# A change to a kernel

A Trainium2 kernel in Tile. Each change is traced through the code before it is run; then its result is given, and at the end why.

## The inputs

The reference program's inputs, by name, type and shape:

~~~text
L0_attn_x: float32 [16, 512, 128]
L0_attn_Wq: float32 [128, 128]
L0_attn_bq: float32 [128]
L0_attn_Wk: float32 [128, 128]
L0_attn_bk: float32 [128]
L0_attn_Wv: float32 [128, 128]
L0_attn_bv: float32 [128]
L0_attn_Wo: float32 [128, 128]
L0_attn_bo: float32 [128]
L0_ffn_gate_w: float32 [8, 128]
L0_ffn_w1: float32 [8, 512, 128]
L0_ffn_w2: float32 [8, 128, 512]
L0_ffn_w3: float32 [8, 512, 128]
~~~

## The kernel

This version passes the check below. Parts that the changes do not touch are left out, as marked.

~~~python
import math
from contextlib import ExitStack
import concourse.bass as bass
import concourse.tile as tile
from concourse import mybir
from concourse._compat import with_exitstack
from concourse.masks import make_identity
F32 = mybir.dt.float32
F32R = mybir.dt.float32r
BF16 = mybir.dt.bfloat16
AF = mybir.ActivationFunctionType
ALU = mybir.AluOpType
AX = mybir.AxisListType
P = 128
NHEADS = 16
DK = 8
NG = 4
# ... lines 18 to 24 stand in the diff
LN_EPS = 1e-5
DEN_MIN = 1e-9
JITTER2 = 0.02
@with_exitstack
def post_ln_layer(
    ctx: ExitStack,
    tc: tile.TileContext,
    x: bass.AP,
    wqT: bass.AP,
    bq: bass.AP,
    wkT: bass.AP,
    bk: bass.AP,
    wvT: bass.AP,
    bv: bass.AP,
    woT: bass.AP,
    bo: bass.AP,
    gateT: bass.AP,
    w1T: bass.AP,
    w2T: bass.AP,
    w3T: bass.AP,
    out: bass.AP,
):
    nc = tc.nc
    B, L, D = x.shape
    E, F = w1T.shape[1], w1T.shape[2]
    NT = L // P
    NFC = F // P
    SCALE = 1.0 / math.sqrt(DK)
    assert D == P and L == 512 and NT == 4
    const = ctx.enter_context(tc.tile_pool(name="const", bufs=1))
    work = ctx.enter_context(tc.tile_pool(name="work", bufs=2))
    small = ctx.enter_context(tc.tile_pool(name="small", bufs=2))
    ps = ctx.enter_context(tc.tile_pool(name="ps", bufs=1, space=bass.MemoryType.PSUM))
    group = ctx.enter_context(tc.tile_pool(name="group", bufs=3))
    dram = ctx.enter_context(tc.tile_pool(name="dram", bufs=2, space=bass.MemoryType.DRAM))
    banks = ps.tile([P, 8, 512], F32, name="banks")
    SCORES, MAXIMA, HIDDEN, ELSE, AV = 0, 2, 4, 6, 7
    freed = {k: 0 for k in range(AV)}
    held = []
    shared = [True]
    dealt = [0]
    def age(*ks):
        return min(dealt[0] - freed[k] if k in freed else -1 for k in ks)
    def take(k):
        del freed[k]
        return k
    def release(*ks):
        for k in ks:
            assert k not in freed
            freed[k] = dealt[0]
# ... lines 75 to 77 left out
        k = home
        return take(k), take(k + 1)
    def pair(ks):
        return banks[:, ks[0] : ks[1] + 1, :]
    def one(dtype=F32):
        def worth(k):
            return age(k, k ^ 1) - 800 if k < ELSE else min(age(k), 800)
        k = max((k for k in sorted(freed) if shared[0] or k >= ELSE), key=worth)
        held.append(take(k))
        bank = banks[:, k, :]
# ... lines 88 to 94 stand in the diff
        def __getattr__(self, name):
            op = getattr(nc.vector, name)
            def counted(*args, **kwargs):
                wide = max(a[:].free_size() for a in args if hasattr(a, "shape"))
                self.walked += wide + self.ISSUE
                return op(*args, **kwargs)
            return counted
    dve = Counted()
    def turned(out, src, identity):
        nc.tensor.transpose(out, src, identity)
        dealt[0] += P
    ident = const.tile([P, P], F32, name="ident")
    make_identity(nc, ident)
    xts = {}
    def load_x(b):
        xt = work.tile([P, NT, D], F32, tag="xt", name=f"xt{b}")
# ... lines 111 to 113 left out
    dense = const.tile([P, 4, D], F32, name="dense")
    for i, w in enumerate((wqT, wkT, wvT, woT)):
        nc.sync.dma_start(dense[:, i, :], w)
    gate = const.tile([P, E], F32, name="gate")
    nc.sync.dma_start(gate, gateT)
    bvb = const.tile([P, D], F32, name="bvb")
    nc.sync.dma_start(bvb, bv.partition_broadcast(P))
    bob = const.tile([P, D], F32, name="bob")
    nc.sync.dma_start(bob, bo.partition_broadcast(P))
    bqk = const.tile([P, 2], F32, name="bqk")
    for i, bias in enumerate((bq, bk)):
# ... lines 125 to 127 left out
    for i in range(NOPS):
        qts.append(const.tile([P, 2, L], F32R, name=f"qt{i}"))
        kts.append(const.tile([P, 2, L], F32R, name=f"kt{i}"))
        mts.append(const.tile([P, 2, L], BF16, name=f"mt{i}"))
    ones_b = const.tile([P, P], BF16, name="ones_b")
    nc.gpsimd.memset(ones_b, 1.0)
    ident_b = const.tile([P, P], BF16, name="ident_b")
    dve.tensor_copy(ident_b, ident)
    keymask = const.tile([P, 1], F32, name="keymask")
# ... lines 137 to 139 left out
    for i in range(2):
        va = const.tile([P, NT, NHEADS, HV], F32, name=f"vaug{i}")
        nc.gpsimd.memset(va, 0.0)
        nc.gpsimd.memset(va[:, :, :, 16:18], 2.0)
        dve.tensor_scalar(
            va[:, 0, :, 17:18], va[:, 0, :, 17:18], keymask, None, ALU.mult
        )
        vaugs.append(va)
    revidx = const.tile([P, E], F32, name="revidx")
    for e in range(E):
        dve.memset(revidx[:, e : e + 1], float(E - e))
    mhalf = const.tile([P, NT], F32, name="mhalf")
    dve.memset(mhalf, -0.5)
    WROW = 2 * F + NFC * D
    wcat = dram.tile([E * P, WROW], F32, name="wcat")
    def concat_weights(part):
# ... lines 156 to 167 stand in the diff
        before, before, pattern=[[1, P]], compare_op=ALU.is_gt, fill=0.0, base=0,
        channel_multiplier=-1,
    )
    zeros = const.tile([P, ZW], F32, name="zeros")
    nc.gpsimd.memset(zeros, 0.0)
    ones = const.tile([P, P], F32, name="ones")
    nc.gpsimd.memset(ones, 1.0)
    ones8 = const.tile([P, E], F32, name="ones8")
# ... lines 176 to 184 stand in the diff
    pidx_i = const.tile([P, 1], mybir.dt.int32, name="pidx_i")
# ... lines 186 to 204 stand in the diff
        mv = small.tile([P, NT, 2], F32, tag="lnmv", name=f"lnmv{tag}")
        for t in range(NT):
            dve.bn_stats(st[:, t, :], z[:, t, :])
            if t % 2 == 1:
                yield None
        for t in range(NT):
            dve.bn_aggr(mv[:, t, :], st[:, t, :])
        rs = small.tile([P, NT], F32, tag="lnrs", name=f"lnrs{tag}")
        dve.tensor_scalar_add(rs, mv[:, :, 1], LN_EPS)
        nc.gpsimd.tensor_tensor(rs, rs, mhalf, ALU.pow)
        yield REST
        yield None
        off = small.tile([P, NT], F32, tag="lnoff", name=f"lnoff{tag}")
        dve.scalar_tensor_tensor(off, mv[:, :, 0], -1.0, rs, ALU.mult, ALU.mult)
        for t in range(NT):
            nc.scalar.activation(
                dst[:, t, 0:D], z[:, t, :], AF.Identity, bias=off[:, t : t + 1],
                scale=rs[:, t : t + 1],
            )
    ONE = "one"
    PAIR = "pair"
    TURN = "turn"
    POOL = "pool"
# ... lines 228 to 231 left out
    def project(b):
        xt = xts[b]
        yield ONE
        pt = one()
# ... lines 236 to 239 left out
        qkrows[b] = [
            dram.tile([NHEADS, HR, L], F32, tag=f"{n}row", name=f"{n}row{b}") for n in "qk"
        ]
        for i, rows in enumerate(qkrows[b]):
# ... lines 244 to 246 left out
            hi = work.tile([P, L], F32R, tag=f"hi{i}", name=f"hi{i}_{b}", bufs=1)
            nc.scalar.activation(hi, qk, AF.Identity, bias=bqk[:, i : i + 1])
            lo = work.tile([P, L], F32R, tag=f"lo{i}", name=f"lo{i}_{b}", bufs=1)
# ... lines 250 to 254 left out
    def values(b):
        yield ONE
        xt, xT = xts.pop(b), xTs.pop(b)
        xb = work.tile([P, NT, D], F32, tag="xb", name=f"xb{b}", bufs=3)
        nc.gpsimd.tensor_tensor(
            xb, xt, bob.unsqueeze(1).to_broadcast([P, NT, D]), ALU.add
        )
        va = vaugs[b % 2]
        pv = one()
        for t in range(NT):
            mm(pv[:, t * D : (t + 1) * D], xT[:, t * P : (t + 1) * P], dense[:, 2, :])
        dve.tensor_tensor(
            va[:, :, :, 0:DK],
            pv.rearrange("p (t h d) -> p t h d", t=NT, d=DK),
            bvb.rearrange("p (h d) -> p h d", d=DK).unsqueeze(1).to_broadcast([P, NT, NHEADS, DK]),
            ALU.add,
        )
        nc.gpsimd.tensor_copy(va[:, 1:NT, :, DK : 2 * DK], va[:, 1:NT, :, 0:DK])
        dve.tensor_scalar(
            va[:, 0, :, DK : 2 * DK], va[:, 0, :, 0:DK], keymask, None, ALU.mult
        )
        xbs[b], vas[b] = xb, va
# ... lines 277 to 279 left out
        for o, rows in zip(operands(b, half), qkrows[b]):
# ... lines 281 to 284 left out
    def maxima(b, n):
        half, s, t, m = n // 16, n // 8 % 2, n // 2 % 4, 1 - n % 2
        qt, kt, _ = operands(b, half)
        if n % 16 == 0:
            nms[b, half] = small.tile([P, NT, 2, 4], F32, tag="nm", name=f"nm{b}_{half}")
        ks = take_pair(MAXIMA)
        pm = pair(ks)
        for u in range(2):
            at = slice(HR * (2 * m + u), HR * (2 * m + u + 1))
# ... lines 294 to 299 left out
        dve.tensor_reduce(nm, pair(ks), AX.X, ALU.max, negate=True)
# ... lines 301 to 327 left out
    def scores(b, n):
        g, c, m = n // 8, n // 2 % 4, n % 2
        qt, kt, mt = operands(b, g // 2)
        ks = take_pair(SCORES)
        pc = pair(ks)
        for first in (True, False):
            for u in range(2):
                at = HR * (2 * m + u)
# ... lines 336 to 351 left out
        nc.scalar.activation(ex, pair(ks), AF.Exp, scale=SCALE)
# ... lines 353 to 367 left out
    def after_attention(b, grp):
        at = work.tile([P, NT, D], F32, tag="turned", name=f"at{b}")
# ... lines 370 to 378 left out
        dve.scalar_tensor_tensor(
            heads[:, :, 17], heads[:, :, 16], DEN_MIN, heads[:, :, 17], ALU.mult, ALU.max
        )
        den = small.tile([P, n, 2], F32, tag="den", name=f"den{b}")
        dve.reciprocal(den, heads[:, :, 16:18])
        yield None
        both = work.tile([P, n, 2, DK], F32, tag="wide", name=f"both{b}")
        dve.tensor_tensor(
            both,
            heads[:, :, 0:16].rearrange("p h (s d) -> p h s d", d=DK),
            den.unsqueeze(3).to_broadcast([P, n, 2, DK]),
            ALU.mult,
        )
        nc.gpsimd.tensor_tensor(
            at.rearrange("p t (h d) -> p (t h) d", d=DK), both[:, :, 0, :], both[:, :, 1, :], ALU.add
# ... lines 394 to 397 left out
        pa = one()
        transposed(pa, [at[:, t, :] for t in range(NT)])
        aT = work.tile([P, L], F32, tag="turned", name=f"aT{b}")
        nc.scalar.copy(aT, pa)
        yield ONE
        pa = one()
        for t in range(NT):
            mm(pa[:, t * D : (t + 1) * D], aT[:, t * P : (t + 1) * P], dense[:, 3, :])
        z = work.tile([P, NT, D], F32, tag="z", name=f"z{b}", bufs=3)
        dve.tensor_tensor(
# ... lines 408 to 454 stand in the diff
        yield ONE
        pg = one()
        for t in range(NT):
            mm(pg[:, t * E : (t + 1) * E], x1T[:, t * P : (t + 1) * P], gate)
        lg = small.tile([P, 2, NT, E], F32, tag="lg", name=f"lg{b}")
        nc.scalar.copy(lg[:, 0, :, :], pg[:, 0 : NT * E].rearrange("p (t e) -> p t e", e=E))
        mx = small.tile([P, 2, NT], F32, tag="mx", name=f"mx{b}")
        oh = small.tile([P, 2, NT, E], F32, tag="oh", name=f"oh{b}")
        ix = small.tile([P, 2, NT], F32, tag="ix", name=f"ix{b}")
        wide = [P, NT, E]
        for s in range(2):
            yield None
            if s == 1:
                dve.scalar_tensor_tensor(
                    lg[:, 1, :, :], oh[:, 0, :, :], -BIG, lg[:, 0, :, :], ALU.mult, ALU.add
                )
            dve.tensor_reduce(mx[:, s, :], lg[:, s, :, :], AX.X, ALU.max)
            eq = small.tile(wide, F32, tag="eq", name=f"eq{b}_{s}")
            dve.tensor_tensor(
                eq, lg[:, s, :, :], mx[:, s, :].unsqueeze(2).to_broadcast(wide), ALU.is_equal
            )
            dve.tensor_tensor(eq, eq, revidx.unsqueeze(1).to_broadcast(wide), ALU.mult)
            dve.tensor_reduce(ix[:, s, :], eq, AX.X, ALU.max)
            dve.tensor_tensor(
# ... lines 479 to 485 stand in the diff
        )
        fac = small.tile([P, 2, NT, E], F32, tag="fac", name=f"fac{b}")
        for s in range(2):
            dve.tensor_tensor(
                fac[:, s, :, :], ab, mx[:, s, :].unsqueeze(2).to_broadcast(wide), ALU.max
            )
        yield None
        dif = small.tile([P, 2 * NT, E], F32, tag="dif", name=f"dif{b}")
        dve.tensor_tensor(
            dif,
            mx.rearrange("p s t -> p (s t)").unsqueeze(2).to_broadcast([P, 2 * NT, E]),
            lg.rearrange("p s t e -> p (s t) e"),
            ALU.subtract,
        )
        keep = small.tile([P, 2 * NT, E], F32, tag="keep", name=f"keep{b}")
        dve.scalar_tensor_tensor(
            keep, fac.rearrange("p s t e -> p (s t) e"), JITTER2, dif, ALU.mult, ALU.is_ge
        )
        ez = small.tile([P, 2 * NT, E], F32, tag="ez", name=f"ez{b}")
        nc.scalar.activation(ez, dif, AF.Exp, scale=-1.0)
        yield None
        dve.tensor_tensor(ez, ez, keep, ALU.mult)
        sm = small.tile([P, 2 * NT], F32, tag="sm", name=f"sm{b}")
        dve.tensor_reduce(sm, ez, AX.X, ALU.add)
        dve.reciprocal(sm, sm)
        dve.scalar_tensor_tensor(
            ez, oh.rearrange("p s t e -> p (s t) e"), 0.5,
            sm.unsqueeze(2).to_broadcast([P, 2 * NT, E]), ALU.mult, ALU.mult,
        )
        dve.tensor_reduce(
            grp.wts[:, i, :, :], ez.rearrange("p (s t) e -> p s t e", s=2), AX.X, ALU.add
# ... lines 517 to 523 left out
        mm(pk[:, 0:n], before, flat)
        mm(pk[:, n : 2 * n], ones, flat)
        pre = small.tile([P, 2, NT, E], F32, tag="pre", name=f"pre{b}")
        nc.scalar.copy(pre, pk[:, 0 : 2 * n].rearrange("p (s t e) -> p s t e", s=2, e=E))
        yield None
        rank = small.tile([P, NT + 1, E], F32, tag="rank", name=f"rank{b}")
        dve.tensor_copy(rank[:, 0, :], grp.count)
        for t in range(NT):
            dve.tensor_tensor(
                rank[:, t + 1, :], rank[:, t, :], pre[:, 1, t, :], ALU.add
            )
        grp.count = rank[:, NT, :]
        full = small.tile(wide, F32, tag="full", name=f"full{b}")
        dve.tensor_tensor(
            full, rank[:, 0:NT, :], pre[:, 0, :, :], ALU.add
        )
        yield None
        own = small.tile([P, 2, NT, E], F32, tag="own", name=f"own{b}")
        for s in range(2):
            dve.tensor_tensor(own[:, s, :, :], oh[:, s, :, :], full, ALU.mult)
        rk = small.tile([P, 2, NT], F32, tag="rk", name=f"rk{b}")
        dve.tensor_reduce(rk, own, AX.X, ALU.add)
        slot = small.tile([P, 2, NT], F32, tag="slot", name=f"slot{b}")
        dve.tensor_scalar(
            slot, ix, -float(grp.cap), float(E * grp.cap), ALU.mult, ALU.add
        )
        sloti = small.tile([P, 2, NT], mybir.dt.int32, tag="sloti", name=f"sloti{b}")
        dve.tensor_tensor(sloti, slot, rk, ALU.add)
        for t in range(NT):
            for s in range(2):
# ... lines 554 to 731 stand in the diff
        n = P * NT * 2
        for _ in range(spare[0]):
            yield REST
        yt = work.tile([P, NT, 2, D], F32, tag="wide", name=f"yt{b}")
        nc.sync.dma_start(
            yt, grp.yd[i * n : (i + 1) * n, :].rearrange("(p t s) d -> p t s d", t=NT, s=2)
        )
        z = work.tile([P, NT, D], F32, tag="z", name=f"z2_{b}", bufs=3)
        nc.sync.dma_start(z.rearrange("p t d -> p (t d)"), grp.x1[i])
        for _ in range(spare[0]):
            yield REST
        yield None
        for t in range(NT):
            w = grp.wts[:, i, :, t : t + 1]
            dve.scalar_tensor_tensor(
                z[:, t, :], yt[:, t, 1, :], w[:, 0, :], z[:, t, :], ALU.mult, ALU.add
            )
            dve.scalar_tensor_tensor(
                z[:, t, :], yt[:, t, 0, :], w[:, 1, :], z[:, t, :], ALU.mult, ALU.add
            )
            if t % 2 == 1:
                yield None
        y = work.tile([P, NT, D], F32, tag="y", name=f"y{b}", bufs=1)
        yield from layernorm(y, z, f"f{b}")
        nc.scalar.dma_start(out[b].rearrange("(p t) d -> p t d", t=NT), y)
    ready, finishing, late = [], [], []
    spare = [3]
    UNITS = 32
    FULL = 2400
# ... lines 761 to 780 stand in the diff
            while held:
                release(held.pop())
            return self.need != "end"
    def start(turn, gen):
        begun.setdefault(turn, []).append(gen)
    def call(f, *args):
        yield None
        f(*args)
    for b in range(B):
        at = UNITS * b
        if b > 0:
            start(at - UNITS + 5, call(load_operands, b, 0))
            start(at - UNITS + 20, call(load_operands, b, 1))
            start(at - UNITS + 3, values(b))
        if b > 1:
            start(at - 2 * UNITS + 8, call(load_x, b))
            start(at - 2 * UNITS + 22, project(b))
# ... lines 798 to 806 stand in the diff
        for gen in (project(0),):
            gen = Steps(gen)
            while gen.more():
                pass
        for half in range(2):
            load_operands(0, half)
        turn, last_final, carry, served = -LEAD, -UNITS, 0, dve.walked
        before_turn = dealt[0]
        end = UNITS * B
        while turn < end + 2 or active or running or finishing or ready or late:
            b, n = divmod(turn, UNITS)
            now, ahead = 0 <= turn < end, turn + LEAD < end
            if turn == end + 2:
                release(AV)
            served = min(served + max(1900, (dealt[0] - before_turn) * 4 // 5 + 300), dve.walked)
            before_turn = dealt[0]
            shared[0] = turn >= end + 2 or all(gen.need == TURN for gen in running)
# ... lines 824 to 826 left out
            if ahead:
                pm = maxima(*divmod(turn + LEAD, UNITS))
            if now:
                exponentials(b, n, next(unit))
            if ahead:
                reduce_maxima(*pm)
                if (turn + LEAD) % 16 == 15:
                    gen = put_maxima((turn + LEAD) // UNITS, (turn + LEAD) % UNITS // 16)
                    active.insert(0, Steps(gen))
            while late:
                late.pop(0)()
            active.extend(Steps(gen) for gen in begun.pop(turn, []))
            if n == 2 and 0 < b <= B:
                g = next(g for g in range(len(GROUPS)) if b <= sum(GROUPS[: g + 1]))
                if g not in grps:
                    grps[g] = Group(g)
                active.append(Steps(after_attention(b - 1, grps[g]), urgent=b == sum(GROUPS[: g + 1])))
            if finishing and (turn - last_final >= UNITS - 10 or turn >= end):
                if sum(gen in active for gen in finals) < (2 if turn >= end else 1):
# ... lines 846 to 854 stand in the diff
            put = False
            for gen in order:
                if gen.need == POOL and put:
                    continue
                if gen.need == REST and turn >= end and running and dealt[0] < gen.rested:
                    continue
                if gen.last is None:
                    gen.last = turn
                free = dve.walked - served < FULL or turn >= end
                late_by = turn - gen.last - (1 if gen.urgent else PATIENCE)
                if gen.need in (ONE, NOW, POOL, REST) or free or late_by > 0:
                    put = put or gen.need == POOL
                    gen.last = turn
                    if not gen.more():
                        active.remove(gen)
            if n % 2 == 1 and 1 < turn <= end + 1:
                weighted(*divmod(turn - 3, UNITS))
            for gen in running:
                if gen.need == TURN:
                    gen.more()
            if running:
# ... lines 876 to 883 stand in the diff
            else:
                carry = 0
            while running and dealt[0] - before_turn < carry:
                gen, at = running[0], dealt[0]
                if gen.need == TURN:
                    break
                if gen.need == PAIR and (not shared[0] or len(freed) < 6):
                    while late:
# ... lines 892 to 898 stand in the diff
    with tc.manual_schedule(
        engines={
            mybir.EngineType.PE, mybir.EngineType.DVE, mybir.EngineType.Activation,
            mybir.EngineType.Pool, mybir.EngineType.SP,
        }
    ):
        everything()
def kernel(**inputs):
    import numpy as np
    import concourse.bacc as bacc
    from concourse.bass_utils import run_bass_kernel_spmd
# ... lines 910 to 913 left out
    E, F, D = g["L0_ffn_w1"].shape
    laid = {
# ... lines 916 to 922 left out
        "w2T": lay(g["L0_ffn_w2"].reshape(E, D, F // P, P), 3, 0, 2, 1),
# ... lines 924 to 927 left out
    for name, a in laid.items():
        arrays[f"in_{name}"] = a
        args.append(
            nc.dram_tensor(f"in_{name}", a.shape, mybir.dt.from_np(a.dtype), kind="ExternalInput").ap()
        )
    args.append(nc.dram_tensor("out_0", laid["x"].shape, F32, kind="ExternalOutput").ap())
# ... lines 934 to 937 left out
~~~

## The check

Each version is built for the chip and then run in the instruction-level simulator with its race detector on. The run must end, and the outputs must be finite and agree with the reference within bounds. A version can fail by a data race, a semaphore race, a deadlock, NaN or inf, wrong values, a read of memory that it has not written, or a refusal by the build. The simulator fills memory that was never written with NaN and refuses most reads of bytes that still belong to an earlier tile. Tile gives a tile its slot at its first write; tiles of one tag take their slots in the order in which the code first writes them, while other ready work may be reordered; a deadlock over slots is found when the kernel is built.

## Change 1, to the kernel above

~~~diff
--- before.py
+++ after.py
@@ -18,7 +18,7 @@
 HR = 32
 NPC = 3
 HV = 32
-GROUPS = (3, 4, 4, 3, 2)
+GROUPS = (7, 6, 3)
 SPG = max(GROUPS)
 BIG = 3.0e38
 LEAD = 20
@@ -88,7 +88,7 @@
         return bank if dtype == F32 else bank.bitcast(dtype)
     def mm(out, lhsT, rhs, start=True, stop=True):
         nc.tensor.matmul(out, lhsT, rhs, start=start, stop=stop)
-        dealt[0] += 2 * rhs.shape[-1]
+        dealt[0] += 2 * rhs.free_size()
     class Counted:
         ISSUE = 150
         walked = 0
@@ -156,12 +156,21 @@
         rows = wcat.rearrange("(e p) c -> p e c", p=P)
         w = (w1T, w3T, w2T.rearrange("p e c d -> p e (c d)"))[part]
         nc.sync.dma_start(rows[:, :, part * F : (part + 1) * F], w)
-    def tiles_of(cap):
-        return 2 * cap // P + E - 1
+    T = 2 * P
+    def full(n):
+        return max(0, 2 * L * n // T - E + 1)
+    def rounds_of(size):
+        rounds, done = {}, 0
+        for n in range(1, size):
+            if full(n) - done >= 4:
+                rounds[n] = full(n) - done
+                done = full(n)
+        rounds[size] = 2 * L * size // T + E - 1 - done
+        return rounds
     CAP = SPG * L
-    JT = CAP // P
-    KT = tiles_of(CAP)
-    ZW = 130
+    JT = CAP // T
+    KT = max(k for size in GROUPS for k in rounds_of(size).values())
+    ZW = 258
     before = const.tile([P, P], F32, name="before")
     nc.gpsimd.memset(before, 1.0)
     nc.gpsimd.affine_select(
@@ -176,9 +185,10 @@
     dve.memset(ones8, 1.0)
     zero8 = const.tile([P, E], F32, name="zero8")
     dve.memset(zero8, 0.0)
-    edge = const.tile([P, JT], F32, name="edge")
+    edges = const.tile([P, 2, JT], F32, name="edges")
     for j in range(JT):
-        dve.memset(edge[:, j : j + 1], float(j * P))
+        dve.memset(edges[:, 0, j : j + 1], float(j * T + T - 1))
+        dve.memset(edges[:, 1, j : j + 1], float(j * T))
     kidx = const.tile([P, KT], F32, name="kidx")
     for k in range(KT):
         dve.memset(kidx[:, k : k + 1], float(k))
@@ -186,19 +196,24 @@
     nc.gpsimd.iota(pidx_i, pattern=[[0, 1]], base=0, channel_multiplier=1)
     pidx = const.tile([P, 1], F32, name="pidx")
     dve.tensor_copy(pidx, pidx_i)
+    slots = const.tile([P, 2], F32, name="slots")
+    for u in range(2):
+        dve.tensor_scalar(slots[:, u : u + 1], pidx, 2.0, float(u), ALU.mult, ALU.add)
     def transposed(dst, src_tiles):
         for t, s in enumerate(src_tiles):
             turned(dst[:, t * P : (t + 1) * P], s, ident)
-    XW = D + 2
+    XW = D + 1
     YROWS = SPG * NT * P * 2
-    token = const.tile([P, SPG, NT], F32, name="token")
-    dve.tensor_scalar_mul(token[:, 0, 0:1], pidx, float(2 * NT))
+    token = const.tile([P, SPG, 2, NT], F32, name="token")
+    dve.tensor_scalar_mul(token[:, 0, 1, 0:1], pidx, float(2 * NT))
     for t in range(1, NT):
-        dve.tensor_scalar_add(token[:, 0, t : t + 1], token[:, 0, 0:1], float(2 * t))
+        dve.tensor_scalar_add(token[:, 0, 1, t : t + 1], token[:, 0, 1, 0:1], float(2 * t))
+    dve.tensor_scalar_add(token[:, 0, 0, :], token[:, 0, 1, :], 1.0)
     for i in range(1, SPG):
-        dve.tensor_scalar_add(token[:, i, :], token[:, 0, :], float(i * P * NT * 2))
-    nobody = const.tile([P, KT], F32, name="nobody")
-    dve.tensor_scalar(nobody, kidx, float(P), float(YROWS), ALU.mult, ALU.add)
+        dve.tensor_scalar_add(token[:, i, :, :], token[:, 0, :, :], float(i * P * NT * 2))
+    nobody = const.tile([P, KT, 2], F32, name="nobody")
+    for u in range(2):
+        dve.tensor_scalar(nobody[:, :, u], kidx, float(T), float(YROWS + u * P), ALU.mult, ALU.add)
     dve.tensor_scalar_add(nobody, nobody, pidx)
     def layernorm(dst, z, tag):
         st = small.tile([P, NT, 6], F32, tag="lnst", name=f"lnst{tag}")
@@ -408,47 +423,50 @@
             z, pa.rearrange("p (t d) -> p t d", d=D), xbs.pop(b), ALU.add
         )
         yield None
-        x1 = work.tile([P, NT, XW], F32, tag="x1", name=f"x1_{b}")
-        nc.gpsimd.tensor_copy(x1[:, :, D], token[:, b - grp.first, :])
-        yield from layernorm(x1, z, f"a{b}")
+        x1 = work.tile([P, 2, NT, XW], F32, tag="x1", name=f"x1_{b}", bufs=1)
+        nc.gpsimd.tensor_copy(x1[:, :, :, D], token[:, b - grp.first, :, :])
+        yield from layernorm(x1[:, 0, :, :], z, f"a{b}")
         nc.scalar.dma_start(
-            grp.x1[b - grp.first].rearrange("p (t d) -> p t d", d=D), x1[:, :, 0:D]
+            grp.x1[b - grp.first].rearrange("p (t d) -> p t d", d=D), x1[:, 0, :, 0:D]
         )
         yield ONE
         px = one()
-        transposed(px, [x1[:, t, 0:D] for t in range(NT)])
+        transposed(px, [x1[:, 0, t, 0:D] for t in range(NT)])
         x1T = work.tile([P, L], F32, tag="turned", name=f"x1T{b}")
         nc.scalar.copy(x1T, px)
         yield from route(b, x1, x1T, grp)
-        if b == grp.first + grp.size - 1:
+        n = b - grp.first + 1
+        if n in grp.rounds:
             yield None
-            yield from plan(grp)
-            ready.append(grp)
+            rnd = Round(grp, n)
+            yield from plan(rnd)
+            ready.append(rnd)
     class Group:
         def __init__(self, g):
             self.g, self.size, self.first = g, GROUPS[g], sum(GROUPS[:g])
             self.cap = self.size * L
-            self.tiles = tiles_of(self.cap)
+            self.rounds = rounds_of(self.size)
             self.puts = f"puts{g}"
             self.gets = f"gets{g}"
             self.xg = xgs[g % 2][0 : E * self.cap, :]
-            self.yd = dram.tile([YROWS + tiles_of(CAP) * P, D], F32, tag="yd", name=f"yd{g}")
+            self.yd = dram.tile([YROWS + KT * T, D], F32, tag="yd", name=f"yd{g}")
             self.x1 = dram.tile([SPG, P, NT * D], F32, tag="x1d", name=f"x1d{g}", bufs=3)
             self.wts = group.tile([P, SPG, 2, NT], F32, tag="wts", name=f"wts{g}")
             self.count = zero8
+            self.done = zero8
+    class Round:
+        def __init__(self, grp, n):
+            self.grp, self.n, self.tiles, self.final = grp, n, grp.rounds[n], n == grp.size
+            self.name = f"{grp.g}_{n}"
             self.at = {}
             self.last = False
     xgs = []
     for i in range(2):
         xgs.append(dram.tile([E * CAP, XW], F32, name=f"xg{i}", bufs=1))
-    CLEARS = 8
-    def clear(i, part):
-        rows = E * CAP // CLEARS
-        wide = rows * XW // P
+    def clear(i, g, e):
+        at = e * GROUPS[g] * L
         nc.sync.dma_start(
-            xgs[i][part * rows : (part + 1) * rows, :]
-            .rearrange("(p r) d -> p (r d)", p=P).rearrange("p (n c) -> p n c", c=ZW),
-            zeros.unsqueeze(1).to_broadcast([P, wide // ZW, ZW]),
+            xgs[i][at : at + T, :].rearrange("(p r) d -> p (r d)", p=P), zeros[:, 0 : T // P * XW]
         )
     def route(b, x1, x1T, grp):
         i = b - grp.first
@@ -479,7 +497,7 @@
                 oh[:, s, :, :], eq, ix[:, s, :].unsqueeze(2).to_broadcast(wide), ALU.is_equal
             )
         yield None
-        nc.gpsimd.tensor_copy(x1[:, :, D + 1], ix[:, 0, :])
+        nc.gpsimd.tensor_copy(x1[:, 1, :, 0:D], x1[:, 0, :, 0:D])
         ab = small.tile(wide, F32, tag="ab", name=f"ab{b}")
         dve.scalar_tensor_tensor(
             ab, lg[:, 0, :, :], -1.0, lg[:, 0, :, :], ALU.mult, ALU.max
@@ -554,178 +572,210 @@
                 yield POOL
                 put = nc.gpsimd.indirect_dma_start(
                     out=grp.xg, out_offset=bass.IndirectOffsetOnAxis(ap=sloti[:, s, t : t + 1], axis=0),
-                    in_=x1[:, t, :], in_offset=None,
+                    in_=x1[:, s, t, :], in_offset=None,
                     bounds_check=E * grp.cap - 1, oob_is_err=True,
                 )
                 tc.declare_no_dep(put.ins, group=grp.puts, reason="rows of different tokens")
                 tc.add_to_no_dep_group(grp.puts, put.ins)
-    def plan(grp):
-        g, I32 = grp.g, mybir.dt.int32
-        JT, KT = grp.cap // P, grp.tiles
-        full = small.tile([P, E, JT], F32, tag="pl_full", name=f"pl_full{g}")
+                for n in grp.rounds:
+                    if n <= i:
+                        tc.add_to_no_dep_group(f"{grp.puts}_{n}", put.ins)
+    def plan(rnd):
+        grp, K, name, I32 = rnd.grp, rnd.tiles, rnd.name, mybir.dt.int32
+        JT = grp.cap // T
+        full = small.tile([P, E, JT], F32, tag="pl_full", name=f"pl_full{name}")
         dve.tensor_tensor(
             full, grp.count.unsqueeze(2).to_broadcast([P, E, JT]),
-            edge[:, 0:JT].unsqueeze(1).to_broadcast([P, E, JT]), ALU.is_gt,
-        )
-        num = small.tile([P, E], F32, tag="pl_num", name=f"pl_num{g}")
+            edges[:, int(rnd.final), 0:JT].unsqueeze(1).to_broadcast([P, E, JT]), ALU.is_gt,
+        )
+        num = small.tile([P, E], F32, tag="pl_num", name=f"pl_num{name}")
         dve.tensor_reduce(num, full, AX.X, ALU.add)
-        end = small.tile([P, E], F32, tag="pl_end", name=f"pl_end{g}")
+        dve.tensor_tensor(num, num, grp.done, ALU.subtract)
+        end = small.tile([P, E], F32, tag="pl_end", name=f"pl_end{name}")
         dve.tensor_tensor_scan(end, ones8, num, 0.0, ALU.mult, ALU.add)
         yield None
-        past = small.tile([P, KT, E], F32, tag="pl_past", name=f"pl_past{g}")
-        wide = [P, KT, E]
+        past = small.tile([P, K, E], F32, tag="pl_past", name=f"pl_past{name}", bufs=1)
+        wide = [P, K, E]
         dve.tensor_tensor(
-            past, kidx[:, 0:KT].unsqueeze(2).to_broadcast(wide), end.unsqueeze(1).to_broadcast(wide), ALU.is_ge
-        )
-        ek = small.tile([P, KT], F32, tag="pl_ek", name=f"pl_ek{g}")
+            past, kidx[:, 0:K].unsqueeze(2).to_broadcast(wide), end.unsqueeze(1).to_broadcast(wide), ALU.is_ge
+        )
+        ek = small.tile([P, K], F32, tag="pl_ek", name=f"pl_ek{name}")
         dve.tensor_reduce(ek, past, AX.X, ALU.add)
-        step = small.tile([P, E], F32, tag="pl_step", name=f"pl_step{g}")
-        dve.tensor_scalar_mul(step, grp.count, -1.0)
-        dve.tensor_tensor(step[:, 0 : E - 1], step[:, 0 : E - 1], grp.count[:, 1:E], ALU.add)
-        steps = small.tile([P, KT, E], F32, tag="pl_steps", name=f"pl_steps{g}", bufs=1)
-        dve.tensor_tensor(steps, past, step.unsqueeze(1).to_broadcast(wide), ALU.mult)
-        own = small.tile([P, KT], F32, tag="pl_own", name=f"pl_own{g}")
-        dve.tensor_reduce(own, steps, AX.X, ALU.add)
-        yield None
-        dve.tensor_tensor(past, past, num.unsqueeze(1).to_broadcast(wide), ALU.mult)
-        jk = small.tile([P, KT], F32, tag="pl_jk", name=f"pl_jk{g}")
-        dve.tensor_reduce(jk, past, AX.X, ALU.add)
-        dve.tensor_tensor(jk, kidx[:, 0:KT], jk, ALU.subtract)
-        dve.tensor_scalar_min(ek, ek, float(E - 1))
-        dve.tensor_scalar_min(jk, jk, float(JT - 1))
-        yield None
-        grp.rows = group.tile([P, 2 * KT], I32, tag="rows", name=f"rows{g}")
-        rows = grp.rows.rearrange("p (k s) -> p k s", s=2)
+        step = small.tile([P, E], F32, tag="pl_step", name=f"pl_step{name}")
+        steps = small.tile([P, K, E], F32, tag="pl_steps", name=f"pl_steps{name}", bufs=1)
+        def chosen(of, less, more, name):
+            dve.scalar_tensor_tensor(step, of, -1.0, less, ALU.mult, ALU.subtract)
+            dve.tensor_tensor(step[:, 0 : E - 1], step[:, 0 : E - 1], of[:, 1:E], ALU.add)
+            dve.tensor_tensor(steps, past, step.unsqueeze(1).to_broadcast(wide), ALU.mult)
+            out = small.tile([P, K], F32, tag=f"pl_{name}", name=f"pl_{name}{rnd.name}")
+            dve.tensor_reduce(out, steps, AX.X, ALU.add)
+            dve.scalar_tensor_tensor(out, out, of[:, 0:1], more, ALU.add, ALU.add)
+            return out
+        jk = chosen(grp.done, num, kidx[:, 0:K], "jk")
+        dve.tensor_scalar_mul(jk, jk, float(T))
+        yield None
+        rnd.rows = group.tile([P, 2 * K], I32, tag="rows", name=f"rows{name}", bufs=4)
+        rows = rnd.rows.rearrange("p (k s) -> p k s", s=2)
+        if not rnd.final:
+            dve.tensor_tensor(end, end, num, ALU.subtract)
+            dve.tensor_scalar(end, end, -1.0, float(K), ALU.mult, ALU.add)
+            dve.tensor_scalar_max(end, end, 0.0)
+            dve.tensor_tensor(end, end, num, ALU.min)
+            done = small.tile([P, E], F32, tag="pl_done", name=f"pl_done{name}")
+            dve.tensor_tensor(done, grp.done, end, ALU.add)
+            grp.done = done
+        else:
+            own = chosen(grp.count, zero8, zero8[:, 0:1].to_broadcast([P, K]), "own")
+            dve.tensor_scalar_min(ek, ek, float(E - 1))
+            first = small.tile([P, K], F32, tag="pl_first", name=f"pl_first{name}")
+            dve.tensor_scalar(first, own, -float(T), 0.0, ALU.add, ALU.max)
+            dve.tensor_tensor(first, first, jk, ALU.min)
+            yield None
+            dve.tensor_tensor(jk, jk, first, ALU.subtract)
+            dve.tensor_tensor(own, own, first, ALU.subtract)
+            rnd.mark = group.tile([P, 2, K, 2], F32, tag="mark", name=f"mark{name}", bufs=2)
+            for u in range(2):
+                at = slots[:, u : u + 1]
+                dve.tensor_scalar(rnd.mark[:, 0, :, u], jk, at, None, ALU.is_le)
+                dve.scalar_tensor_tensor(
+                    rnd.mark[:, 0, :, u], own, at, rnd.mark[:, 0, :, u], ALU.is_gt, ALU.mult
+                )
+            mine, other = rnd.mark[:, 0, :, :], rnd.mark[:, 1, :, :]
+            dve.tensor_tensor(other, mine, nobody[:, 0:K, :], ALU.mult)
+            dve.tensor_tensor(other, nobody[:, 0:K, :], other, ALU.subtract)
+            jk = first
+        yield None
         dve.tensor_scalar_mul(rows[:, :, 0], ek, float(P))
-        dve.tensor_scalar_mul(jk, jk, float(P))
         dve.scalar_tensor_tensor(rows[:, :, 1], ek, float(grp.cap), jk, ALU.mult, ALU.add)
-        dve.tensor_scalar_add(jk, jk, pidx)
-        grp.mark = group.tile([P, 3, KT], F32, tag="mark", name=f"mark{g}")
-        dve.tensor_scalar(grp.mark[:, 0, :], ek, -1.0, float(E), ALU.mult, ALU.add)
-        dve.scalar_tensor_tensor(
-            grp.mark[:, 1, :], own, grp.count[:, 0:1], jk, ALU.add, ALU.is_gt
-        )
-        dve.tensor_tensor(grp.mark[:, 2, :], grp.mark[:, 1, :], nobody[:, 0:KT], ALU.mult)
-        dve.tensor_tensor(grp.mark[:, 2, :], nobody[:, 0:KT], grp.mark[:, 2, :], ALU.subtract)
     FETCHES = 4
-    def rows_of(grp, k):
+    def rows_of(rnd, k):
         if k % FETCHES == 0:
-            why = "plan() clamps both"
-            n = min(2 * FETCHES, 2 * (grp.tiles - k))
+            why = "plan() bounds both"
+            n = min(2 * FETCHES, 2 * (rnd.tiles - k))
             _, at = nc.values_load_multi_w_load_instructions(
-                grp.rows[0:1, 2 * k : 2 * k + n], engines=[mybir.EngineType.SP], min_val=0,
+                rnd.rows[0:1, 2 * k : 2 * k + n], engines=[mybir.EngineType.SP], min_val=0,
                 max_val=E * CAP, skip_runtime_bounds_check_because=why,
             )
-            grp.at[k // FETCHES] = [
+            rnd.at[k // FETCHES] = [
                 nc.s_assert_within(
-                    r, 0, (E * grp.cap - P) if i % 2 else (E - 1) * P,
+                    r, 0, (E * rnd.grp.cap - T) if i % 2 else (E - 1) * P,
                     skip_runtime_bounds_check_because=why,
                 )
                 for i, r in enumerate(at)
             ]
-        return grp.at[k // FETCHES][k % FETCHES * 2 : k % FETCHES * 2 + 2]
-    def fetch_tokens(grp, k):
-        xs = work.tile([P, XW], F32, tag="xs", name=f"xs{grp.g}_{k}", bufs=7)
-        nc.sync.dma_start(xs, grp.xg[bass.ds(rows_of(grp, k)[1], P), :])
+        return rnd.at[k // FETCHES][k % FETCHES * 2 : k % FETCHES * 2 + 2]
+    def fetch_tokens(rnd, k):
+        xs = work.tile([P, 2, XW], F32, tag="xs", name=f"xs{rnd.name}_{k}", bufs=5)
+        get = nc.sync.dma_start(
+            xs, rnd.grp.xg[bass.ds(rows_of(rnd, k)[1], T), :].rearrange("(p u) d -> p u d", u=2)
+        )
+        tc.declare_no_dep(
+            get.ins, group=f"{rnd.grp.puts}_{rnd.n}", reason="rows of tokens of later rounds"
+        )
+        tc.add_to_no_dep_group(rnd.grp.puts, get.ins)
         return xs
-    def fetch_weights(grp, k):
-        ws = work.tile([P, WROW], F32, tag="ws", name=f"ws{grp.g}_{k}", bufs=7)
-        at = grp.at[k // FETCHES][k % FETCHES * 2]
+    def fetch_weights(rnd, k):
+        ws = work.tile([P, WROW], F32, tag="ws", name=f"ws{rnd.name}_{k}", bufs=6)
+        at = rnd.at[k // FETCHES][k % FETCHES * 2]
         nc.sync.dma_start(ws, wcat[bass.ds(at, P), :])
         return ws
-    def experts(grp):
-        g, KT = grp.g, grp.tiles
-        wss, xss, xsTs, hTs, tos, puts = {}, {}, {}, {}, {}, []
-        def up(k, s, ks):
-            for c in range(NFC):
-                if c == NFC // 2:
-                    yield None
-                f = s * F + c * P
-                mm(banks[:, ks[s], c * P : (c + 1) * P], wss[k][:, f : f + P], xsTs[k])
-        def activate(k, ks):
-            th = work.tile([P, 512], F32, tag="th", name=f"th{g}_{k}", bufs=2)
+    def experts(rnd):
+        grp, K, name = rnd.grp, rnd.tiles, rnd.name
+        wss, xss, yxs, hTs, tos, puts = {}, {}, {}, {}, {}, []
+        def up(k, q, s, ks):
+            for c in range(2):
+                f = s * F + (2 * q + c) * P
+                mm(
+                    banks[:, ks[s], c * T : (c + 1) * T].rearrange("p (u t) -> p u t", u=2),
+                    wss[k][:, f : f + P], yxs[k][:, :, 1, :],
+                )
+        def activate(i, ks):
+            th = work.tile([P, 512], F32, tag="th", name=f"th{name}_{i}", bufs=2)
             nc.scalar.activation(th, banks[:, ks[0], :], AF.Tanh, scale=0.5)
-            hT = work.tile([P, 512], F32, tag="hT", name=f"hT{g}_{k}", bufs=3)
+            hT = work.tile([P, 512], F32, tag="hT", name=f"hT{name}_{i}", bufs=5)
             def before():
                 dve.scalar_tensor_tensor(th, th, 1.0, banks[:, ks[0], :], ALU.add, ALU.mult)
                 release(ks[0])
             def beside():
                 dve.tensor_tensor(hT, th, banks[:, ks[1], :], ALU.mult)
                 release(ks[1])
-                hTs[k] = hT
+                hTs[i] = hT
             late.append(before)
             return beside
-        def down_and_turn(j, k):
-            pt = one()
-            yx = work.tile([P, 2, D], F32, tag="yx", name=f"yx{g}_{k}", bufs=5)
-            lo, hi = 0 if j >= 0 else 1, 2 if k < KT else 1
-            if k < KT:
-                xs = xss.pop(k)
-                turned(pt[:, D : 2 * D], xs[:, 0:D], ident)
-                xsTs[k] = yx[:, 1, :]
-                to = small.tile([P, 1], F32, tag="to", name=f"to{g}_{k}", bufs=6)
-                mark = grp.mark[:, :, k : k + 1]
-                nc.gpsimd.tensor_scalar(
-                    to, xs[:, D + 1 : D + 2], mark[:, 0, :], xs[:, D : D + 1],
-                    ALU.is_equal, ALU.add,
-                )
-                tos[k] = small.tile([P, 1], mybir.dt.int32, tag="toi", name=f"toi{g}_{k}", bufs=8)
-                nc.gpsimd.tensor_scalar(
-                    tos[k], to, mark[:, 1, :], mark[:, 2, :], ALU.mult, ALU.add
-                )
+        def down_and_turn(k, u):
+            j, pt = k - 3, one()
+            if u == 0:
+                yxs[k] = work.tile([P, 2, 2, D], F32, tag="yx", name=f"yx{name}_{k}", bufs=4)
+            lo, hi = 0 if j >= 0 else 1, 2 if k < K else 1
+            if k < K:
+                xs = xss[k] if u == 0 else xss.pop(k)
+                turned(pt[:, D : 2 * D], xs[:, u, 0:D], ident)
+                if u == 0:
+                    tos[k] = small.tile([P, 2], mybir.dt.int32, tag="toi", name=f"toi{name}_{k}", bufs=7)
+                    if not rnd.final:
+                        nc.gpsimd.tensor_copy(tos[k], xs[:, :, D])
+                if rnd.final:
+                    nc.gpsimd.tensor_scalar(
+                        tos[k][:, u : u + 1], xs[:, u, D : D + 1], rnd.mark[:, 0, k, u : u + 1],
+                        rnd.mark[:, 1, k, u : u + 1], ALU.mult, ALU.add,
+                    )
             if j >= 0:
-                while j not in hTs:
+                while 2 * j + 1 not in hTs:
                     late.pop(0)()
-                ws, hT = wss.pop(j), hTs.pop(j)
                 for c in range(NFC):
+                    at = c % 2 * T + u * P
                     mm(
-                        pt[:, 0:D], hT[:, c * P : (c + 1) * P],
-                        ws[:, 2 * F + c * D : 2 * F + (c + 1) * D],
+                        pt[:, 0:D], hTs[2 * j + c // 2][:, at : at + P],
+                        wss[j][:, 2 * F + c * D : 2 * F + (c + 1) * D],
                         start=(c == 0), stop=(c == NFC - 1),
                     )
             nc.scalar.copy(
-                yx[:, lo:hi, :], pt[:, lo * D : hi * D].rearrange("p (s d) -> p s d", d=D)
+                yxs[k][:, u, lo:hi, :], pt[:, lo * D : hi * D].rearrange("p (s d) -> p s d", d=D)
             )
             if j >= 0:
-                puts.append((yx, tos.pop(j)))
+                puts.append((yxs[k][:, u, 0, :], tos[j][:, u : u + 1]))
+                if u == 1:
+                    del wss[j], hTs[2 * j], hTs[2 * j + 1], tos[j]
         def put_results():
-            yx, to = puts.pop(0)
+            y, to = puts.pop(0)
             put = nc.gpsimd.indirect_dma_start(
                 out=grp.yd, out_offset=bass.IndirectOffsetOnAxis(ap=to, axis=0),
-                in_=yx[:, 0, :], in_offset=None,
-                bounds_check=YROWS + tiles_of(CAP) * P - 1, oob_is_err=True,
+                in_=y, in_offset=None, bounds_check=YROWS + KT * T - 1, oob_is_err=True,
             )
             tc.declare_no_dep(put.ins, group=grp.gets, reason="rows of different slots")
             tc.add_to_no_dep_group(grp.gets, put.ins)
-        for k in range(TOKENS):
-            xss[k] = fetch_tokens(grp, k)
+        for k in range(min(TOKENS, K)):
+            xss[k] = fetch_tokens(rnd, k)
             if k < AHEAD:
-                wss[k] = fetch_weights(grp, k)
+                wss[k] = fetch_weights(rnd, k)
         for _ in range(WAIT):
             yield TURN
-        for k in range(2):
+        for k, u in ((0, 0), (0, 1), (1, 0)):
             yield ONE
-            down_and_turn(-1, k)
-        for k in range(KT + 2):
-            grp.last = k >= KT - 2
-            if k < KT:
+            down_and_turn(k, u)
+        for i in range(2 * K + 3):
+            k, q = divmod(i, 2)
+            rnd.last = k >= K - 1
+            if k < K:
                 yield PAIR
                 ks = take_pair(HIDDEN)
-                yield from up(k, 0, ks)
-                beside = activate(k, ks)
-            if k > 1 or k + 2 < KT:
+                up(k, q, 0, ks)
+                beside = activate(i, ks)
+            turn = (k + 2, 0) if q else (k + 1, 1)
+            if turn[0] < K or turn[0] >= 3:
                 yield ONE
                 while puts:
                     put_results()
-                down_and_turn(k - 2, k + 2)
-            if k < KT:
+                down_and_turn(*turn)
+            if k < K:
                 yield None
-                yield from up(k, 1, ks)
+                up(k, q, 1, ks)
                 late.append(beside)
-                if k + TOKENS < KT:
-                    xss[k + TOKENS] = fetch_tokens(grp, k + TOKENS)
-                if k + AHEAD < KT:
-                    wss[k + AHEAD] = fetch_weights(grp, k + AHEAD)
+                if q == 1:
+                    if k + TOKENS < K:
+                        xss[k + TOKENS] = fetch_tokens(rnd, k + TOKENS)
+                    if k + AHEAD < K:
+                        wss[k + AHEAD] = fetch_weights(rnd, k + AHEAD)
         put_results()
     def finish(grp, i):
         b = grp.first + i
@@ -761,20 +811,21 @@
     PATIENCE = 3
     WAIT = 4
     AHEAD = 3
-    TOKENS = 5
-    PAUSE = 2400
+    TOKENS = 4
+    PAUSE = 3600
     CHAIN = 42
     BASE = 1450
-    TILE = 12 * 2 * P + P
+    TILE = 8 * 2 * T + 8 * 2 * P + 2 * P
+    READY = [sum(GROUPS[:g]) + n for g, size in enumerate(GROUPS) for n in rounds_of(size)]
     grps, active, begun, finals, running = {}, [], {}, [], []
     class Steps:
         def __init__(self, gen, urgent=False):
             self.gen, self.urgent, self.last = gen, urgent, None
             self.more()
-        def of(self, grp):
-            self.grp, self.left = grp, grp.tiles * TILE
-            after = grp.first + grp.size + (GROUPS[grp.g + 1] if grp.g + 1 < len(GROUPS) else 0)
-            self.until = UNITS * after + CHAIN + WAIT - 2
+        def of(self, rnd):
+            self.rnd, self.left = rnd, rnd.tiles * TILE
+            after = [n for n in READY if n > rnd.grp.first + rnd.n]
+            self.until = UNITS * min(after, default=B) + CHAIN + WAIT - 2
             return self
         def more(self):
             self.need, self.rested = next(self.gen, "end"), dealt[0] + PAUSE
@@ -798,9 +849,9 @@
     start(-LEAD + 1, call(load_x, 1))
     start(-LEAD + 4, project(1))
     start(-LEAD + 8, values(0))
-    for part in range(CLEARS):
-        start(-8 + 5 * part, call(clear, 0, part))
-        start(UNITS + 8 + 4 * part, call(clear, 1, part))
+    for e in range(E):
+        for g in range(len(GROUPS)):
+            start((UNITS + 8 if g % 2 else -8) + 4 * e + g, call(clear, g % 2, g, e))
     for part in range(3):
         start(UNITS - 8 + 4 * part, call(concat_weights, part))
     def everything():
@@ -846,9 +897,9 @@
                     finals.append(Steps(finishing.pop(0)))
                     active.append(finals[-1])
                     last_final = turn
-            if ready and all(gen.grp.last for gen in running) and len(running) < 2:
-                grp = ready.pop(0)
-                running.append(Steps(experts(grp)).of(grp))
+            if ready and all(gen.rnd.last for gen in running) and len(running) < 2:
+                rnd = ready.pop(0)
+                running.append(Steps(experts(rnd)).of(rnd))
             gen = next((gen for gen in active if gen.need == ONE), None)
             order = [gen] if gen else []
             order += [gen for gen in active if gen.need != ONE]
@@ -876,8 +927,8 @@
                 gen = running[0]
                 goal = gen.left / max(gen.until - turn, 1)
                 if turn >= end:
-                    goal = TILE // 2
-                    spare[0] = 1 if gen.grp.g < len(GROUPS) - 1 or finishing else 0
+                    goal = TILE // 4
+                    spare[0] = 1 if gen.rnd.grp.g < len(GROUPS) - 1 or finishing else 0
                 elif turn < end:
                     goal += BASE
                 carry += goal
@@ -892,7 +943,9 @@
                         late.pop(0)()
                 if not gen.more():
                     running.pop(0)
-                    finishing.extend(finish(gen.grp, i) for i in range(gen.grp.size))
+                    if gen.rnd.final:
+                        grp = gen.rnd.grp
+                        finishing.extend(finish(grp, i) for i in range(grp.size))
                 gen.left -= dealt[0] - at
             carry = max(-600, min(600, carry - dealt[0] + before_turn))
             turn += 1
~~~

### Trace

1. Hunks in order.
   - GROUPS becomes (7, 6, 3), so SPG = 7.
   - `mm` counts `free_size()`.
   - Tiles become T = 256 rows, and rounds replace one plan per group; ZW = 258.
   - `edges`, `token`, `nobody` are reshaped, `slots` is new; XW = 129.
   - `x1` becomes [P, 2, NT, 129] with bufs=1.
   - Class `Round` is new, and `clear` writes 256 rows per expert and group.
   - Each put sends `x1[:, s, t, :]`, and puts join extra no-dep groups.
   - `plan` is rewritten, with `rows` at bufs 4 and `mark` at bufs 2.
   - Fetches: xs bufs 5, ws bufs 6. `experts` is halved by q and u: hT 5, yx 4, toi 7.
   - Scheduler constants, clear times and `final` handling change.

2. Rounds. `full(n)` is 1024n//256 − 7 = 4n − 7. For size 7: n=2 gives 1, no round; n=3 gives 5; n=4, 5, 6 give 4 each; the last is 28 + 7 − 17 = 18. Size 6 gives 5, 4, 4, 18; size 3 gives only 19. KT = 19. Can an early round lack full tiles? Eight experts waste at most 8·255 rows, so the sum of floors is at least 4n − 7. It cannot.

3. Plan arithmetic. `edges[:, 0]` is jT+255 under is_gt, a floor; `edges[:, 1]` is jT, a ceiling; `int(rnd.final)` picks. In `chosen`, step = −of − less, plus of[e+1]. Over passed experts the sum plus of[0] plus k telescopes to done[ek] + k − (earlier num), the right tile. Expert 7's step lacks a next term, so a surplus k gives own = 0 and jk = (k − total)·256.
   - Final, own = 300, jk = 256: first = min(44, 256) = 44; jk−first = 212, own−first = 256; slots 212..255 are marked, rows 256..299.
   - Surplus: first = 0, own = 0, all marks 0, `ek` clamped to 7.
   - `end` then becomes min(max(K − earlier, 0), num), the tiles taken; `done` advances by it.

4. Does a tile read DRAM never written? A final tile has own ≥ 256, where rows first..first+255 are below own, or own < 256, where it reads rows 0..255 of that expert. `clear` fills e·cap .. e·cap+255 for each group's own cap. Its source is 2·129 = 258 columns and `zeros` has 258. Early tiles are full. Group 2 shares xgs[0] with group 0; leftovers there are finite and masked. Clears for buffer 0 end at turn −8+28+2 = 22, before the first chain at 34. No NaN source here.

5. Destinations. `token[:, :, 0]` is base+1 and `[:, :, 1]` base; `finish` weighs `yt[:, t, 1, :]` with w[:, 0], consistent with s=0. `nobody` peaks at YROWS + 18·256 + 128 + 127, inside YROWS + 19·256. Dummy rows are distinct and only one final round exists per group. Largest token is below 28672, exact in fp32.

6. Unordered gets and puts on xg. A round-n get ignores group `puts_n`, whose members satisfy `n <= i`, batches after the round. Puts ignore gets through `add_to_no_dep_group(rnd.grp.puts, get.ins)`. Do the rows overlap? Early tiles lie below floor(count/256)·256 and later puts land at rank ≥ count. A final round ignores none, as i < size. Group 2 puts carry `puts2`, so their order after group 0's gets stays. The rows are disjoint in fact.

7. Experts by hand. Prelude turns (0,0), (0,1), (1,0); i=0 turns (1,1), i=1 (2,0), i=2 (2,1), i=3 (3,0) with j=0.
   - up(1) at i=2 has both halves from the prelude and i=0.
   - Down of j=0 at i=3 needs hTs[1], activated at i=1; the `while` drains `late`.
   - Column order agrees: `up` writes c·T + u·P with f = 2q+c, and down takes hTs[2j+c//2] at c%2·T + u·P.
   - Last i = 2K+2 gives (K+2, 1), j = K−1, and the closing `put_results` sends the last half.
   - `up` is no longer a generator and is called plainly.

8. Slots there. hT: the read of 2j ends at i = 2j+4 and tile 2j+5 is written after, so 5 suffice. ws: at the end of i=2k+1 tiles k−1..k+3 live, 5 of 6; at handover 3 old plus 3 new fit. xs: k+2..k+4 of 5. yx: tile k+4 starts at i = 2k+5, after up(k) at 2k+1. toi: seven tiles outlast the put near 2k+5. `fetch_weights` uses `at` filled by the token fetch one tile ahead. For K=5 the last load takes n=2. The second running round stops at ONE until it heads the list.

9. PSUM. The up matmul output is 256 fp32 columns in half a bank, one matmul per half with no accumulation across. The Trainium skill's PSUM page limits an output to one bank and clears bits, not data, so the second half leaves the first. Down accumulation follows the transpose into other columns of one bank, one open group.

10. `rhs.free_size()` on `gate`, a tile: `Counted` calls it on `a[:]`. Tiles in this code take `unsqueeze`, `rearrange` and `bitcast` directly, so the call is plausible; the class is not printed. This stays a small risk.

11. Space: xs +1472, hT +4096, yx +3072, ws −6144, x1 −32, zeros +512; plan tiles shrink as K falls from 39 to at most 19 and `past` goes to one buffer. Growth is small.

12. x1 with one buffer. Could x1 of batch b+1 be written before the last put of batch b stands in the code? Chains start 32 turns apart. After its x1 write a chain has about a dozen None or ONE steps and eight POOL steps; the x1 write itself comes several steps into the next chain. Older generators come first in `active`, and with DVE room each step takes one turn, so about 25 turns pass against 32. With PATIENCE a None step may take four, and CHAIN = 42 hints at about 40 turns from start. The next x1 write would then stand near turn 32+10, close behind. A crossing would leave the Pool queue waiting on a put behind it. Nothing printed shows a crossing.

13. Other lifetimes. wts has 3 for 3 and `mark` 2, whose first is used up long before the third. `rows` at 4 covers the short ready queue. Count read in `own` is final, since no later batch is in the group.

14. The forecast weighs the single x1 buffer as the main danger, a slot cycle at the build. The riskiest new access, the early get beside later puts, closes on `if n <= i` together with the full-tile edge. No certain failure was found, so a pass is expected.

Verdict before the run: it passes the check (chance of passing: 70 in 100).

### Result

The version deadlocked.

~~~text
DeadlockException: Deadlock detected!
Tile x1_14_12468 (needed by I-12469, InstTensorCopy from kernel.py::427) is waiting for a slot of tag 'x1' of pool 'work' (bufs=1); all of that tag's slots are held by x1_13_11628.
Tile xs1_6_12_12783 (needed by I-12801, InstDMACopy from kernel.py::669) is waiting for a slot of tag 'xs' of pool 'work' (bufs=5); all of that tag's slots are held by xs1_6_10_12588, xs1_6_11_12692, xs1_6_7_12227, xs1_6_8_12346, xs1_6_9_12494.
If the tiles on a line above must be live at the same time, raise bufs= for their tag or give some of them another tag.
  line 987, in kernel: with tile.TileContext(nc) as tc:
~~~

## Trying a fix

Step 12 found it: I-12469, the Pool copy opening `x1_14`, stands before the last puts of `x1_13`, and `bufs=1` gives one slot; `xs1_6_12` stalls behind it. Two slots are needed; trimming `hT` to 4 and `yx` to 3 pays for the second.

~~~diff
--- before.py
+++ after.py
@@ -424,5 +424,5 @@
         )
         yield None
-        x1 = work.tile([P, 2, NT, XW], F32, tag="x1", name=f"x1_{b}", bufs=1)
+        x1 = work.tile([P, 2, NT, XW], F32, tag="x1", name=f"x1_{b}", bufs=2)
         nc.gpsimd.tensor_copy(x1[:, :, :, D], token[:, b - grp.first, :, :])
         yield from layernorm(x1[:, 0, :, :], z, f"a{b}")
@@ -693,5 +693,5 @@
             th = work.tile([P, 512], F32, tag="th", name=f"th{name}_{i}", bufs=2)
             nc.scalar.activation(th, banks[:, ks[0], :], AF.Tanh, scale=0.5)
-            hT = work.tile([P, 512], F32, tag="hT", name=f"hT{name}_{i}", bufs=5)
+            hT = work.tile([P, 512], F32, tag="hT", name=f"hT{name}_{i}", bufs=4)
             def before():
                 dve.scalar_tensor_tensor(th, th, 1.0, banks[:, ks[0], :], ALU.add, ALU.mult)
@@ -706,5 +706,5 @@
             j, pt = k - 3, one()
             if u == 0:
-                yxs[k] = work.tile([P, 2, 2, D], F32, tag="yx", name=f"yx{name}_{k}", bufs=4)
+                yxs[k] = work.tile([P, 2, 2, D], F32, tag="yx", name=f"yx{name}_{k}", bufs=3)
             lo, hi = 0 if j >= 0 else 1, 2 if k < K else 1
             if k < K:
~~~

With two slots `x1_14` need not await `x1_13`. The second costs 4128 bytes per partition; the trims return 4096. `hT` of step i is first written in `beside`, after `down_and_turn` of step i read tile i-4. `yx` k+3 starts at i=2k+3, after `up(k)` at 2k+1. The order of instructions stays, so a third live `x1` is unlikely. A fault hidden behind the deadlock remains the main risk. Chance of passing: 80 in 100.

The patched version passed the check.

The pass confirms that a second `x1` slot ends the cycle; the patched version was not run on a chip. The patch cures the fault for the check. It gives up one `hT` and one `yx` buffer of the change. The note on `hT` holds as worded for even i only: at odd i `down_and_turn` reads tiles i-3 and i-2, and tile i-4 was last read one step earlier, so four slots suffice there too. No run tested those trims alone, nor shows that the space was needed. That the last puts of `x1_13` come later is inferred, since the message names only the holding tile; lines of the scheduler are left out.

## Why change 1 failed

The settled slot behaviour decides the case: a tile takes its slot at its first write and keeps it until its last access. If both stand in one in-order queue, with the new write first, the queue waits for work behind itself. Before the change x1 named no count, so the pool's `bufs=2` let two successive chains overlap.

Two slots suffice while a chain trails by less than two batches.

On a chip. The build stops while the instructions are being ordered, so no program exists and nothing reaches a chip.

The trace in hindsight. Step 12 went wrong. It found the place and the mechanism, then closed it with "Nothing printed shows a crossing" after assuming about 25 turns.

A printed count from the x1 write to the last put gives ten None, one REST, two ONE and eight POOL steps, 21 in all, left-out lines aside. That stays under 32 only if at most three of the None steps are held back to four turns. When `free` is false and the chain is not urgent, `PATIENCE = 3` makes each None wait four turns: 40 + 1 + 2 + 8 = 51. The code puts no bound at 32, and `CHAIN = 42` pointed the same way. Which turn the crossing falls on depends on `dve.walked`, which the step did not compute.

Its "Older generators come first" also overlooks that a ONE step goes to the head of `order`. Step 14 named the x1 slot as the main danger and still forecast a pass.

To carry over. When a change cuts a tag to one buffer in interleaved generators, compare the longest throttled span from first write to last traced access with the spacing of the chains, using the scheduler's patience rule and not the unthrottled step count. If the next first write and the last accesses share one in-order queue, an overlap of the two spans is a slot cycle.
